# A change to a kernel

A Trainium2 kernel in Tile for eight cores. Each change is traced through the code before it is run; then its result is given, and at the end why.

## The inputs

From the reference program:

~~~python
kernel_name = 'mk_recurrent_d1_jaxref_r8_c8ed87'
~~~

The reference program's inputs, by name, type and shape, before any split over the cores:

~~~text
L0_attn_x: bfloat16 [1, 1024, 512]
L0_attn_wq: bfloat16 [512, 512]
L0_attn_bq: bfloat16 [512]
L0_attn_wk: bfloat16 [512, 128]
L0_attn_bk: bfloat16 [128]
L0_attn_wv: bfloat16 [512, 128]
L0_attn_bv: bfloat16 [128]
L0_ffn_W: bfloat16 [512, 512]
L0_ffn_b: bfloat16 [512]
L0_ffn_A: bfloat16 [8, 512, 16]
L0_ffn_B: bfloat16 [8, 16, 512]
L0_ffn_p_scores: bfloat16 [8]
~~~

## The kernel

This version passes the check below.

~~~python
import numpy as np
import concourse.bass as bass
from concourse import mybir
from concourse.replica_groups import get_cc_xor_peer_info
F32, BF, FH = mybir.dt.float32, mybir.dt.bfloat16, mybir.dt.float16
ALU = mybir.AluOpType
ACTF = mybir.ActivationFunctionType
AX = mybir.AxisListType
SHIFT = 45.0
def input_shard_spec():
    return {}
def rope_tables():
    inv = 1.0 / 10000.0 ** (np.arange(0, 16, 2, dtype=np.float32) / 16)
    ang = np.arange(1024, dtype=np.float32)[None, :] * inv[:, None]
    c8, s8 = np.cos(ang), np.sin(ang)
    c16, s16 = np.concatenate([c8, c8]), np.concatenate([-s8, s8])
    cos = np.tile(c16, (8, 1))
    sin = np.tile(s16, (8, 1))
    qt = np.tile(np.concatenate([c16, s16]), (4, 1))
    both = np.stack([cos, sin, qt], 1).astype(np.float16)
    return both
def kernel(tc, ins, outs):
    nc = tc.nc
    ins = {k: v[tuple([slice(None)] * len(v.shape))] for k, v in ins.items()}
    x = ins["L0_attn_x"][0]
    out = outs[0][0]
    wq, bq, wk, bk, wv, bv = (ins["L0_attn_" + n] for n in ("wq", "bq", "wk", "bk", "wv", "bv"))
    W, b, A, Bm, ps = (ins["L0_ffn_" + n] for n in ("W", "b", "A", "B", "p_scores"))
    tabs = rope_tables()
    tab_d = nc.inline_tensor(np.ascontiguousarray(np.concatenate([tabs, tabs], 2)), name="ropetab")
    id_d = nc.inline_tensor(np.eye(128, dtype=np.float16), name="idh")
    id32_d = nc.inline_tensor(np.eye(128, dtype=np.float32), name="idf")
    pid = nc.sync.partition_id()
    import contextlib
    with contextlib.ExitStack() as es:
        cst = es.enter_context(tc.sbuf_pool(name="cst", bufs=1))
        wrk = es.enter_context(tc.sbuf_pool(name="wrk", bufs=3))
        pp = es.enter_context(tc.sbuf_pool(name="pp", bufs=4))
        psS = es.enter_context(tc.psum_pool(name="psS", bufs=2))
        psA = es.enter_context(tc.psum_pool(name="psA", bufs=1))
        psW = es.enter_context(tc.psum_pool(name="psW", bufs=2))
        nc.scalar.preload_act_table_set("natural_log_exp_and_others")
        xs = [cst.tile([128, 512], BF, name=f"x{j}") for j in range(8)]
        tab = cst.tile([128, 3, 1024], FH, name="tab")
        for j in range(8):
            off = nc.sync.snap(((pid + j) % 8) * 128)
            nc.sync.dma_start(out=xs[j][:], in_=x[bass.ds(off, 128), :])
            if j == 1:
                o = nc.sync.snap(pid * 128)
                for t in range(3):
                    nc.sync.dma_start(out=tab[:, t, :], in_=tab_d[:, t, bass.ds(o, 1024)])
        idh = cst.tile([128, 128], FH, name="idh")
        idf = cst.tile([128, 128], F32, name="idf")
        nc.scalar.dma_start(out=idh[:], in_=id_d[:, :])
        wk_r = cst.tile([128, 5, 128], BF, name="wk_r")
        wv_r = cst.tile([128, 5, 128], BF, name="wv_r")
        wq_r = cst.tile([128, 5, 512], BF, name="wq_r")
        nc.gpsimd.memset(wk_r[:, 4, :], 0.0)
        nc.gpsimd.memset(wq_r[:, 4, :], 0.0)
        nc.gpsimd.memset(wv_r[:, 4, :], 0.0)
        bz = cst.tile([128, 512], BF, name="bz")
        nc.gpsimd.memset(bz[:], 0.0)
        ones = cst.tile([128, 128], FH, name="ones")
        nc.gpsimd.memset(ones[:], 1.0)
        nc.scalar.dma_start(out=wk_r[:, 0:4, :], in_=wk.rearrange("(c p) n -> p c n", p=128))
        nc.scalar.dma_start(out=wk_r[0:1, 4, :], in_=bk.unsqueeze(0))
        nc.scalar.dma_start(out=wq_r[:, 0:4, :], in_=wq.rearrange("(c p) n -> p c n", p=128))
        nc.scalar.dma_start(out=wq_r[0:1, 4, :], in_=bq.unsqueeze(0))
        nc.scalar.dma_start(out=wv_r[:, 0:4, :], in_=wv.rearrange("(c p) n -> p c n", p=128))
        nc.scalar.dma_start(out=wv_r[0:1, 4, :], in_=bv.unsqueeze(0))
        nc.gpsimd.dma_start(out=idf[:], in_=id32_d[:, :])
        nc.gpsimd.dma_start(out=bz[0:1, :], in_=b.unsqueeze(0))
        A_r = cst.tile([128, 4, 8, 16], BF, name="A_r")
        for c in range(4):
            nc.gpsimd.dma_start(out=A_r[:, c], in_=A[:, c * 128:(c + 1) * 128, :].rearrange("e p r -> p e r"))
        B_r = cst.tile([128, 512], BF, name="B_r")
        nc.gpsimd.dma_start(out=B_r[:], in_=Bm.rearrange("e r o -> (e r) o"))
        p_c = cst.tile([128, 1], BF, name="p_c")
        nc.gpsimd.dma_start(out=p_c[:], in_=ps.unsqueeze(1).broadcast_to([8, 16]).unsqueeze(2))
        W_r = cst.tile([128, 4, 512], BF, name="W_r")
        nc.gpsimd.dma_start(out=W_r[:], in_=W.rearrange("(c p) n -> p c n", p=128))
        wk1 = cst.tile([128, 5, 2, 4, 2, 16], BF, name="wk1")
        wk2 = cst.tile([128, 5, 2, 4, 2, 16], BF, name="wk2")
        kin = wk_r[:].rearrange("p c (g d) -> p (c g) d", d=16)
        k1 = wk1[:].rearrange("p c f j u d -> p (c f j) u d")
        k2 = wk2[:].rearrange("p c f j u d -> p (c f j) u d")
        for u in range(2):
            nc.vector.tensor_copy(out=k1[:, :, u, :], in_=kin)
            for h in range(2):
                nc.vector.tensor_copy(out=k2[:, :, u, h * 8:h * 8 + 8], in_=kin[:, :, 8 - h * 8:16 - h * 8])
        wqx = cst.tile([128, 5, 2, 4, 4, 32], BF, name="wqx")
        for r in range(4):
            qin = wq_r[:].rearrange("p c (f j r d) -> p (c f) j r d", d=16, r=4, j=4)[:, :, :, r, :]
            qx = wqx[:].rearrange("p c f r j e -> p (c f) r j e")[:, :, r]
            nc.vector.tensor_copy(out=qx[:, :, :, 0:16], in_=qin)
            for h in range(2):
                nc.vector.tensor_copy(out=qx[:, :, :, 16 + h * 8:24 + h * 8], in_=qin[:, :, :, 8 - h * 8:16 - h * 8])
        khat = cst.tile([128, 2, 1024], FH, name="khat")
        vaug = cst.tile([128, 8, 8, 32], BF, name="vaug")
        nc.gpsimd.memset(vaug[:], 0.0)
        nc.gpsimd.memset(vaug[:, :, :, 16:17], 1.0)
        xnT = [cst.tile([128, 4, 128], FH, name=f"xnT{j}") for j in range(8)]
        qh = cst.tile([128, 2, 4, 128], FH, name="qh")
        def chunk(j):
            st = wrk.tile([128, 6], F32, name="st")
            nc.vector.bn_stats(out=st[:], in_=xs[j][:])
            mv = wrk.tile([128, 2], F32, name="mv")
            nc.vector.bn_aggr(out=mv[:], in_=st[:])
            ve = wrk.tile([128, 1], F32, name="ve")
            nc.vector.tensor_scalar(out=ve[:], in0=mv[:, 1:2], scalar1=1e-5, scalar2=None, op0=ALU.add)
            lv = wrk.tile([128, 1], F32, name="lv")
            nc.scalar.activation(out=lv[:], in_=ve[:], func=ACTF.Ln)
            rs = wrk.tile([128, 1], F32, name="rs")
            nc.scalar.activation(out=rs[:], in_=lv[:], func=ACTF.Exp, scale=-0.5)
            xn = wrk.tile([128, 512], FH, name="xn")
            eng = nc.vector if j < 2 else nc.gpsimd
            nc.vector.tensor_scalar(out=xn[:], in0=xs[j][:], scalar1=mv[:, 0:1], scalar2=rs[:],
                                    op0=ALU.subtract, op1=ALU.mult)
            tp = psW.tile([128, 4, 128], FH, name="tp", tag="w")
            for c in range(4):
                nc.tensor.transpose(tp[:, c, :], xn[:, c * 128:(c + 1) * 128], idh[:])
            nc.vector.tensor_copy(out=xnT[j][:], in_=tp[:])
            kp = psW.tile([128, 2, 2, 128], F32, name="kp", tag="w")
            for v, wx in ((0, wk1), (1, wk2)):
                for f in range(2):
                    for c in range(5):
                        nc.tensor.matmul(kp[:, v, f, :], lhsT=wx[:, c, f].rearrange("p j u d -> p (j u d)"),
                                         rhs=xnT[j][:, c, :] if c < 4 else ones[:], start=c == 0, stop=c == 4)
            t1 = wrk.tile([128, 2, 128], FH, name="t1")
            t2 = wrk.tile([128, 2, 128], FH, name="t2")
            for v, t in ((0, t1), (1, t2)):
                nc.vector.tensor_tensor(out=t[:], in0=kp[:, v], op=ALU.mult,
                                        in1=tab[:, v, j * 128:(j + 1) * 128].unsqueeze(1).broadcast_to([128, 2, 128]))
            nc.gpsimd.tensor_tensor(out=khat[:, :, j * 128:(j + 1) * 128], in0=t1[:], in1=t2[:], op=ALU.add)
            vp = psW.tile([128, 128], F32, name="vp", tag="w")
            for c in range(5):
                nc.tensor.matmul(vp[:], lhsT=xnT[j][:, c, :] if c < 4 else ones[:], rhs=wv_r[:, c, :],
                                 start=c == 0, stop=c == 4)
            nc.vector.tensor_copy(out=vaug[:, j, :, 0:16], in_=vp[:].rearrange("p (g d) -> p g d", d=16))
        def qproj():
            for f in range(2):
                qp = psW.tile([128, 4, 128], F32, name="qp", tag="w")
                for r in range(4):
                    for c in range(5):
                        nc.tensor.matmul(qp[:, r, :], lhsT=wqx[:, c, f, r].rearrange("p j e -> p (j e)"),
                                         rhs=xnT[0][:, c, :] if c < 4 else ones[:], start=c == 0, stop=c == 4)
                nc.vector.tensor_tensor(out=qh[:, f], in0=qp[:], op=ALU.mult,
                                        in1=tab[:, 2, 0:128].unsqueeze(1).broadcast_to([128, 4, 128]))
        acc = [psA.tile([128, 4, 128], F32, name=f"acc{f}") for f in range(2)]
        cnt = {}
        def attn(j, f):
            for jj in range(2):
                S = psS.tile([128, 2, 512], F32, name="S")
                P = pp.tile([128, 2, 512], BF, name="P")
                for u in range(2):
                    g = jj * 2 + u
                    nc.tensor.matmul(S[:, u, :], lhsT=khat[32 * g:32 * g + 32, f, j * 128:(j + 1) * 128],
                                     rhs=qh[32 * g:32 * g + 32, f].rearrange("p r q -> p (r q)"),
                                     start=True, stop=True, tile_position=(32 * g, 0))
                nc.scalar.activation(out=P[:], in_=S[:], func=ACTF.Exp, scale=0.25, bias=nbias[:])
                for u in range(2):
                    g = jj * 2 + u
                    n = cnt.get((f, g), 0)
                    cnt[(f, g)] = n + 1
                    nc.tensor.matmul(acc[f][32 * g:32 * g + 32].rearrange("p r q -> p (r q)"),
                                     lhsT=vaug[:, j, f * 4 + g, :], rhs=P[:, u, :],
                                     start=n == 0, stop=n == 7, tile_position=(0, 32 * g))
        nbias = cst.tile([128, 1], F32, name="nbias")
        nc.vector.memset(nbias[:], -SHIFT)
        g_t = cst.tile([128, 512], F32, name="g_t")
        def ffn():
            WT = cst.tile([128, 4, 512], BF, name="WT")
            idb = cst.tile([128, 128], BF, name="idb")
            nc.vector.tensor_copy(out=idb[:], in_=idh[:])
            for c in range(4):
                wp = psW.tile([128, 512], BF, name="wp", tag="w")
                for o in range(4):
                    nc.tensor.transpose(wp[:, o * 128:(o + 1) * 128], W_r[:, o, c * 128:(c + 1) * 128], idb[:])
                nc.vector.tensor_copy(out=WT[:, c, :], in_=wp[:])
            zp = psW.tile([128, 512], F32, name="zp", tag="w")
            for c in range(5):
                nc.tensor.matmul(zp[:], lhsT=xnT[0][:, c, :] if c < 4 else ones[:],
                                 rhs=WT[:, c, :] if c < 4 else bz[:], start=c == 0, stop=c == 4)
            z = cst.tile([128, 512], F32, name="z")
            nc.vector.tensor_copy(out=z[:], in_=zp[:])
            up = psW.tile([128, 128], F32, name="up", tag="w")
            for c in range(4):
                nc.tensor.matmul(up[:], lhsT=A_r[:, c].rearrange("p e r -> p (e r)"), rhs=xnT[0][:, c, :],
                                 start=c == 0, stop=c == 3)
            uT = cst.tile([128, 128], FH, name="uT")
            nc.vector.tensor_scalar(out=uT[:], in0=up[:], scalar1=p_c[:], scalar2=None, op0=ALU.mult)
            mp = psW.tile([128, 512], F32, name="mp", tag="w")
            nc.tensor.matmul(mp[:], lhsT=uT[:], rhs=B_r[:], start=True, stop=True)
            m = cst.tile([128, 512], F32, name="m")
            nc.vector.tensor_copy(out=m[:], in_=mp[:])
            n2 = cst.tile([128, 2], F32, name="n2")
            junk = cst.tile([128, 512], F32, name="junk")
            junk2 = cst.tile([128, 512], F32, name="junk2")
            nc.vector.scalar_tensor_tensor(out=junk[:], in0=z[:], scalar=1.0, in1=z[:], op0=ALU.mult, op1=ALU.mult,
                                           accum_out=n2[:, 0:1])
            nc.vector.scalar_tensor_tensor(out=junk2[:], in0=m[:], scalar=1.0, in1=m[:], op0=ALU.mult, op1=ALU.mult,
                                           accum_out=n2[:, 1:2])
            nc.vector.tensor_scalar(out=n2[:], in0=n2[:], scalar1=1e-18, scalar2=None, op0=ALU.max)
            ln = cst.tile([128, 2], F32, name="ln")
            nc.scalar.activation(out=ln[:], in_=n2[:], func=ACTF.Ln)
            nr = cst.tile([128, 2], F32, name="nr")
            nc.scalar.activation(out=nr[:], in_=ln[:], func=ACTF.Exp, scale=0.5)
            gm = cst.tile([128, 1], F32, name="gm")
            nc.vector.tensor_scalar(out=gm[:], in0=nr[:, 1:2], scalar1=1e-6, scalar2=None, op0=ALU.add)
            nc.vector.reciprocal(out=gm[:], in_=gm[:])
            nc.vector.scalar_tensor_tensor(out=gm[:], in0=gm[:], scalar=0.5, in1=nr[:, 0:1], op0=ALU.mult, op1=ALU.mult)
            nc.vector.tensor_scalar(out=gm[:], in0=gm[:], scalar1=1.0, scalar2=None, op0=ALU.min)
            h = cst.tile([128, 512], F32, name="h")
            nc.vector.scalar_tensor_tensor(out=h[:], in0=m[:], scalar=gm[:], in1=z[:], op0=ALU.mult, op1=ALU.add)
            e = cst.tile([128, 512], F32, name="e")
            nc.scalar.activation(out=e[:], in_=h[:], func=ACTF.Exp, scale=-1.0)
            nc.vector.tensor_scalar(out=e[:], in0=e[:], scalar1=1.0, scalar2=None, op0=ALU.add)
            nc.vector.reciprocal(out=e[:], in_=e[:])
            nc.vector.tensor_tensor(out=g_t[:], in0=h[:], in1=e[:], op=ALU.mult)
        ob = [cst.tile([128, 256], BF, name=f"ob{f}") for f in range(2)]
        def fin(f):
            ac = cst.tile([128, 4, 128], F32, name=f"ac{f}")
            nc.vector.tensor_copy(out=ac[:], in_=acc[f][:])
            T = psW.tile([128, 4, 4, 32], F32, name="T", tag="w")
            for r in range(4):
                nc.tensor.transpose(T[:, r].rearrange("q j e -> q (j e)"), ac[:, r, :], idf[:])
            rc = cst.tile([128, 4, 4], F32, name=f"rc{f}")
            nc.vector.reciprocal(out=rc[:].unsqueeze(3), in_=T[:, :, :, 16:17])
            s = cst.tile([128, 4, 4, 16], F32, name=f"s{f}")
            nc.vector.tensor_tensor(out=s[:], in0=T[:, :, :, 0:16].rearrange("q r j d -> q j r d"),
                                    in1=rc[:].rearrange("q r j -> q j r").unsqueeze(3).broadcast_to([128, 4, 4, 16]), op=ALU.mult)
            s2 = s[:].rearrange("q j r d -> q (j r d)")
            nc.vector.tensor_tensor(out=s2, in0=s2, in1=g_t[:, f * 256:(f + 1) * 256], op=ALU.mult)
            nc.vector.tensor_tensor(out=ob[f][:], in0=s2, in1=xs[0][:, f * 256:(f + 1) * 256], op=ALU.add)
        rcv = [cst.tile([128, 7, 256], BF, name=f"rcv{f}") for f in range(2)]
        for f in range(2):
            nc.gpsimd.memset(rcv[f][:], 0.0)
        def gather(f, tcc):
            for arm in tc.SwitchCoreId([mybir.EngineType.Pool], n=128):
                rank = arm.logical % 8
                if rank == 0:
                    tcc.wait_entry_barrier(synchronizes=[rcv[f][:]])
                    n = 0
                    for r in range(1, 8):
                        n += mask(arm.logical - rank + r, r).peer_dma_mask.bit_count()
                    tcc.wait_inc(tcc.sems[f], n, acquire=[rcv[f][:]])
                else:
                    p = mask(arm.logical, rank)
                    tcc.remote_dma(rcv[f][:, rank - 1, :], ob[f][:], remote_sem=tcc.sems[f], pid=p.peer_pid,
                                   routing_id=p.peer_routing_id, dma_engine_mask=p.peer_dma_mask)
            nc.sync.dma_start(out=out[0:128, f * 256:(f + 1) * 256], in_=ob[f][:])
            nc.sync.dma_start(out=out[128:1024, f * 256:(f + 1) * 256].rearrange("(s p) c -> p s c", p=128),
                              in_=rcv[f][:])
        def mask(logical, rank):
            return get_cc_xor_peer_info(logical, rank)
        chunk(0)
        qproj()
        for j in range(8):
            if j + 1 < 8:
                chunk(j + 1)
            attn(j, 0)
            attn(j, 1)
            if j == 2:
                ffn()
        fin(0)
        fin(1)
        with tc.collective(replica_groups=[list(range(8))], shared_outs=[r[:] for r in rcv], sems=2) as tcc:
            gather(0, tcc)
            gather(1, tcc)
~~~

## The check

Each version is built for the chip and then run in the instruction-level simulator with its race detector on. The run must end, and the outputs must be finite and agree with the reference within bounds. A version can fail by a data race, a semaphore race, a deadlock, NaN or inf, wrong values, a read of memory that it has not written, or a refusal by the build. The simulator fills memory that was never written with NaN and refuses most reads of bytes that still belong to an earlier tile. Tile gives a tile its slot at its first write; tiles of one tag take their slots in the order in which the code first writes them, while other ready work may be reordered; a deadlock over slots is found when the kernel is built. The race detector takes semaphore waits and drains, with what follows from them, as order. Queue order serves between TensorE's matmuls and transposes, except in the row-tile case below; on another engine it does not order a compute instruction's write after an earlier compute instruction's read, whatever the distance. It also counts as data races, when nothing orders them, two engines on one PSUM bank and 32-partition quadrant, reads included; two matmuls from different row tiles of one tiling mode into one bank and quadrant; and two Pool instructions in which different Q7 cores both read or both write the same 16 partitions, the cores being counted from each operand's start partition. A wait on an engine's compute instruction covers its earlier compute instructions. Most reads of SBUF or PSUM bytes last written under another tensor's name are refused, padding included.

## Change 1, to the kernel above

~~~diff
--- before.py
+++ after.py
@@ -1,3 +1,4 @@
+import contextlib
 import numpy as np
 import concourse.bass as bass
 from concourse import mybir
@@ -5,7 +6,7 @@
 F32, BF, FH = mybir.dt.float32, mybir.dt.bfloat16, mybir.dt.float16
 ALU = mybir.AluOpType
 ACTF = mybir.ActivationFunctionType
-AX = mybir.AxisListType
+ET = mybir.EngineType
 SHIFT = 45.0
 def input_shard_spec():
     return {}
@@ -13,12 +14,8 @@
     inv = 1.0 / 10000.0 ** (np.arange(0, 16, 2, dtype=np.float32) / 16)
     ang = np.arange(1024, dtype=np.float32)[None, :] * inv[:, None]
     c8, s8 = np.cos(ang), np.sin(ang)
-    c16, s16 = np.concatenate([c8, c8]), np.concatenate([-s8, s8])
-    cos = np.tile(c16, (8, 1))
-    sin = np.tile(s16, (8, 1))
-    qt = np.tile(np.concatenate([c16, s16]), (4, 1))
-    both = np.stack([cos, sin, qt], 1).astype(np.float16)
-    return both
+    cs = np.concatenate([c8, c8, -s8, s8]).astype(np.float16)
+    return np.tile(cs, (4, 1)), np.ascontiguousarray(cs.T)
 def kernel(tc, ins, outs):
     nc = tc.nc
     ins = {k: v[tuple([slice(None)] * len(v.shape))] for k, v in ins.items()}
@@ -26,244 +23,356 @@
     out = outs[0][0]
     wq, bq, wk, bk, wv, bv = (ins["L0_attn_" + n] for n in ("wq", "bq", "wk", "bk", "wv", "bv"))
     W, b, A, Bm, ps = (ins["L0_ffn_" + n] for n in ("W", "b", "A", "B", "p_scores"))
-    tabs = rope_tables()
-    tab_d = nc.inline_tensor(np.ascontiguousarray(np.concatenate([tabs, tabs], 2)), name="ropetab")
+    ktab_np, qtab_np = rope_tables()
+    ktab_d = nc.inline_tensor(ktab_np, name="ktab")
+    qtab_d = nc.inline_tensor(qtab_np, name="qtab")
     id_d = nc.inline_tensor(np.eye(128, dtype=np.float16), name="idh")
     id32_d = nc.inline_tensor(np.eye(128, dtype=np.float32), name="idf")
-    pid = nc.sync.partition_id()
-    import contextlib
     with contextlib.ExitStack() as es:
         cst = es.enter_context(tc.sbuf_pool(name="cst", bufs=1))
         wrk = es.enter_context(tc.sbuf_pool(name="wrk", bufs=3))
-        pp = es.enter_context(tc.sbuf_pool(name="pp", bufs=4))
+        pp = es.enter_context(tc.sbuf_pool(name="pp", bufs=5))
         psS = es.enter_context(tc.psum_pool(name="psS", bufs=2))
         psA = es.enter_context(tc.psum_pool(name="psA", bufs=1))
         psW = es.enter_context(tc.psum_pool(name="psW", bufs=2))
+        es.enter_context(tc.manual_schedule(engines={ET.PE, ET.Activation, ET.DVE, ET.Pool, ET.SP}))
+        def sb(shape, dt, name):
+            return cst.tile(shape, dt, name=name)
+        xs = [sb([128, 512], BF, f"x{j}") for j in range(8)]
+        ktab = sb([128, 1024], FH, "ktab_s")
+        qtab = sb([128, 32], FH, "qtab_s")
+        idh = sb([128, 128], FH, "idh_s")
+        idf = sb([128, 128], F32, "idf_s")
+        wk_r = sb([128, 4, 128], BF, "wk_r")
+        wv_r = sb([128, 4, 128], BF, "wv_r")
+        wq_r = sb([128, 4, 512], BF, "wq_r")
+        bqb = sb([1, 2, 512], BF, "bqb")
+        bkr = sb([1, 128], BF, "bkr")
+        bvb = sb([128, 128], BF, "bvb")
+        W_r = sb([128, 4, 512], BF, "W_r")
+        A_r = sb([128, 4, 8, 16], BF, "A_r")
+        B_r = sb([128, 512], BF, "B_r")
+        p_c = sb([128, 1], BF, "p_c")
+        nc.scalar.dma_start(out=wk_r[:], in_=wk.rearrange("(c p) n -> p c n", p=128))
+        wq_v = wq.rearrange("(c p) n -> p c n", p=128)
+        nc.scalar.dma_start(out=wq_r[:], in_=wq_v)
         nc.scalar.preload_act_table_set("natural_log_exp_and_others")
-        xs = [cst.tile([128, 512], BF, name=f"x{j}") for j in range(8)]
-        tab = cst.tile([128, 3, 1024], FH, name="tab")
-        for j in range(8):
-            off = nc.sync.snap(((pid + j) % 8) * 128)
-            nc.sync.dma_start(out=xs[j][:], in_=x[bass.ds(off, 128), :])
-            if j == 1:
-                o = nc.sync.snap(pid * 128)
-                for t in range(3):
-                    nc.sync.dma_start(out=tab[:, t, :], in_=tab_d[:, t, bass.ds(o, 1024)])
-        idh = cst.tile([128, 128], FH, name="idh")
-        idf = cst.tile([128, 128], F32, name="idf")
-        nc.scalar.dma_start(out=idh[:], in_=id_d[:, :])
-        wk_r = cst.tile([128, 5, 128], BF, name="wk_r")
-        wv_r = cst.tile([128, 5, 128], BF, name="wv_r")
-        wq_r = cst.tile([128, 5, 512], BF, name="wq_r")
-        nc.gpsimd.memset(wk_r[:, 4, :], 0.0)
-        nc.gpsimd.memset(wq_r[:, 4, :], 0.0)
-        nc.gpsimd.memset(wv_r[:, 4, :], 0.0)
-        bz = cst.tile([128, 512], BF, name="bz")
-        nc.gpsimd.memset(bz[:], 0.0)
-        ones = cst.tile([128, 128], FH, name="ones")
+        for arm in tc.SwitchCoreId([ET.SP], n=128):
+            rank = arm.logical % 8
+            def lx(j):
+                g = (rank + j) % 8
+                nc.sync.dma_start(out=xs[j][:], in_=x[g * 128:(g + 1) * 128, :])
+            o = rank * 128
+            lx(0)
+            nc.sync.dma_start(out=idh[:], in_=id_d[:, :])
+            nc.sync.dma_start(out=qtab[:], in_=qtab_d[o:o + 128, :])
+            nc.sync.dma_start(out=ktab[:, 0:1024 - o], in_=ktab_d[:, o:1024])
+            lx(1)
+            nc.sync.dma_start(out=wv_r[:], in_=wv.rearrange("(c p) n -> p c n", p=128))
+            if o:
+                nc.sync.dma_start(out=ktab[:, 1024 - o:1024], in_=ktab_d[:, 0:o])
+            for j in range(2, 8):
+                lx(j)
+        warm = sb([128, 512], BF, "warm")
+        nc.gpsimd.memset(warm[:], 0.0)
+        ones = sb([1, 128], FH, "ones")
         nc.gpsimd.memset(ones[:], 1.0)
-        nc.scalar.dma_start(out=wk_r[:, 0:4, :], in_=wk.rearrange("(c p) n -> p c n", p=128))
-        nc.scalar.dma_start(out=wk_r[0:1, 4, :], in_=bk.unsqueeze(0))
-        nc.scalar.dma_start(out=wq_r[:, 0:4, :], in_=wq.rearrange("(c p) n -> p c n", p=128))
-        nc.scalar.dma_start(out=wq_r[0:1, 4, :], in_=bq.unsqueeze(0))
-        nc.scalar.dma_start(out=wv_r[:, 0:4, :], in_=wv.rearrange("(c p) n -> p c n", p=128))
-        nc.scalar.dma_start(out=wv_r[0:1, 4, :], in_=bv.unsqueeze(0))
-        nc.gpsimd.dma_start(out=idf[:], in_=id32_d[:, :])
-        nc.gpsimd.dma_start(out=bz[0:1, :], in_=b.unsqueeze(0))
-        A_r = cst.tile([128, 4, 8, 16], BF, name="A_r")
+        nc.gpsimd.dma_start(out=bqb[:, 0], in_=bq.unsqueeze(0))
+        nc.gpsimd.dma_start(out=bkr[:], in_=bk.unsqueeze(0))
+        vaug = sb([128, 8, 8, 32], BF, "vaug")
+        nc.gpsimd.memset(vaug[:, :, :, 16:32], 0.0)
+        nc.gpsimd.memset(vaug[:, :, :, 16:17], 1.0)
+        nc.gpsimd.dma_start(out=bqb[:, 1], in_=b.unsqueeze(0))
+        nc.gpsimd.dma_start(out=W_r[:], in_=W.rearrange("(c p) n -> p c n", p=128))
         for c in range(4):
             nc.gpsimd.dma_start(out=A_r[:, c], in_=A[:, c * 128:(c + 1) * 128, :].rearrange("e p r -> p e r"))
-        B_r = cst.tile([128, 512], BF, name="B_r")
         nc.gpsimd.dma_start(out=B_r[:], in_=Bm.rearrange("e r o -> (e r) o"))
-        p_c = cst.tile([128, 1], BF, name="p_c")
         nc.gpsimd.dma_start(out=p_c[:], in_=ps.unsqueeze(1).broadcast_to([8, 16]).unsqueeze(2))
-        W_r = cst.tile([128, 4, 512], BF, name="W_r")
-        nc.gpsimd.dma_start(out=W_r[:], in_=W.rearrange("(c p) n -> p c n", p=128))
-        wk1 = cst.tile([128, 5, 2, 4, 2, 16], BF, name="wk1")
-        wk2 = cst.tile([128, 5, 2, 4, 2, 16], BF, name="wk2")
-        kin = wk_r[:].rearrange("p c (g d) -> p (c g) d", d=16)
-        k1 = wk1[:].rearrange("p c f j u d -> p (c f j) u d")
-        k2 = wk2[:].rearrange("p c f j u d -> p (c f j) u d")
-        for u in range(2):
-            nc.vector.tensor_copy(out=k1[:, :, u, :], in_=kin)
+        nc.gpsimd.dma_start(out=idf[:], in_=id32_d[:, :])
+        nc.gpsimd.dma_start(out=bvb[:], in_=bv.unsqueeze(0).broadcast_to([128, 128]))
+        wps = psW.tile([128, 512], F32, name="wps", tag="w")
+        for i in range(9):
+            nc.tensor.matmul(wps[:], lhsT=warm[:, 0:128], rhs=warm[:], start=True, stop=True)
+        wkx = sb([128, 4, 2, 4, 2, 16], BF, "wkx")
+        bkx = sb([1, 2, 4, 2, 16], BF, "bkx")
+        def expand(eng, dst, src):
+            eng(out=dst[:, :, 0, :], in_=src)
             for h in range(2):
-                nc.vector.tensor_copy(out=k2[:, :, u, h * 8:h * 8 + 8], in_=kin[:, :, 8 - h * 8:16 - h * 8])
-        wqx = cst.tile([128, 5, 2, 4, 4, 32], BF, name="wqx")
-        for r in range(4):
-            qin = wq_r[:].rearrange("p c (f j r d) -> p (c f) j r d", d=16, r=4, j=4)[:, :, :, r, :]
-            qx = wqx[:].rearrange("p c f r j e -> p (c f) r j e")[:, :, r]
-            nc.vector.tensor_copy(out=qx[:, :, :, 0:16], in_=qin)
-            for h in range(2):
-                nc.vector.tensor_copy(out=qx[:, :, :, 16 + h * 8:24 + h * 8], in_=qin[:, :, :, 8 - h * 8:16 - h * 8])
-        khat = cst.tile([128, 2, 1024], FH, name="khat")
-        vaug = cst.tile([128, 8, 8, 32], BF, name="vaug")
-        nc.gpsimd.memset(vaug[:], 0.0)
-        nc.gpsimd.memset(vaug[:, :, :, 16:17], 1.0)
-        xnT = [cst.tile([128, 4, 128], FH, name=f"xnT{j}") for j in range(8)]
-        qh = cst.tile([128, 2, 4, 128], FH, name="qh")
-        def chunk(j):
+                eng(out=dst[:, :, 1, h * 8:h * 8 + 8], in_=src[:, :, 8 - h * 8:16 - h * 8])
+        def act_copy(out, in_):
+            nc.scalar.activation(out=out, in_=in_, func=ACTF.Copy)
+        expand(act_copy, wkx[:].rearrange("p c f j u d -> p (c f j) u d"), wk_r[:].rearrange("p c (g d) -> p (c g) d", d=16))
+        khat = sb([128, 2, 1024], FH, "khat")
+        xnT = [sb([128, 4, 128], FH, f"xnT{j}") for j in range(8)]
+        xn = [sb([128, 512], FH, f"xn{j}") for j in range(8)]
+        mv = sb([128, 8, 2], F32, "mv")
+        lv = sb([128, 8], F32, "lv")
+        rs = sb([128, 8], F32, "rs")
+        epsb = sb([128, 1], F32, "epsb")
+        shb = sb([128, 1], F32, "shb")
+        nc.vector.memset(epsb[:], 1e-5)
+        nc.vector.memset(shb[:], -SHIFT)
+        def stats(j):
             st = wrk.tile([128, 6], F32, name="st")
             nc.vector.bn_stats(out=st[:], in_=xs[j][:])
-            mv = wrk.tile([128, 2], F32, name="mv")
-            nc.vector.bn_aggr(out=mv[:], in_=st[:])
-            ve = wrk.tile([128, 1], F32, name="ve")
-            nc.vector.tensor_scalar(out=ve[:], in0=mv[:, 1:2], scalar1=1e-5, scalar2=None, op0=ALU.add)
-            lv = wrk.tile([128, 1], F32, name="lv")
-            nc.scalar.activation(out=lv[:], in_=ve[:], func=ACTF.Ln)
-            rs = wrk.tile([128, 1], F32, name="rs")
-            nc.scalar.activation(out=rs[:], in_=lv[:], func=ACTF.Exp, scale=-0.5)
-            xn = wrk.tile([128, 512], FH, name="xn")
-            eng = nc.vector if j < 2 else nc.gpsimd
-            nc.vector.tensor_scalar(out=xn[:], in0=xs[j][:], scalar1=mv[:, 0:1], scalar2=rs[:],
+            nc.vector.bn_aggr(out=mv[:, j], in_=st[:])
+        def rstd(a, z):
+            nc.scalar.activation(out=lv[:, a:z], in_=mv[:, a:z, 1], func=ACTF.Ln, bias=epsb[:])
+            nc.scalar.activation(out=rs[:, a:z], in_=lv[:, a:z], func=ACTF.Exp, scale=-0.5)
+        def norm(j):
+            nc.vector.tensor_scalar(out=xn[j][:], in0=xs[j][:], scalar1=mv[:, j, 0:1], scalar2=rs[:, j:j + 1],
                                     op0=ALU.subtract, op1=ALU.mult)
+        def T(j):
             tp = psW.tile([128, 4, 128], FH, name="tp", tag="w")
             for c in range(4):
-                nc.tensor.transpose(tp[:, c, :], xn[:, c * 128:(c + 1) * 128], idh[:])
+                nc.tensor.transpose(tp[:, c, :], xn[j][:, c * 128:(c + 1) * 128], idh[:])
             nc.vector.tensor_copy(out=xnT[j][:], in_=tp[:])
-            kp = psW.tile([128, 2, 2, 128], F32, name="kp", tag="w")
-            for v, wx in ((0, wk1), (1, wk2)):
-                for f in range(2):
-                    for c in range(5):
-                        nc.tensor.matmul(kp[:, v, f, :], lhsT=wx[:, c, f].rearrange("p j u d -> p (j u d)"),
-                                         rhs=xnT[j][:, c, :] if c < 4 else ones[:], start=c == 0, stop=c == 4)
-            t1 = wrk.tile([128, 2, 128], FH, name="t1")
-            t2 = wrk.tile([128, 2, 128], FH, name="t2")
-            for v, t in ((0, t1), (1, t2)):
-                nc.vector.tensor_tensor(out=t[:], in0=kp[:, v], op=ALU.mult,
-                                        in1=tab[:, v, j * 128:(j + 1) * 128].unsqueeze(1).broadcast_to([128, 2, 128]))
-            nc.gpsimd.tensor_tensor(out=khat[:, :, j * 128:(j + 1) * 128], in0=t1[:], in1=t2[:], op=ALU.add)
+        def K(j, halves=(0, 1), kp=None):
+            kp = kp or psW.tile([128, 2, 128], F32, name="kp", tag="w")
+            for f in halves:
+                for c in range(4):
+                    nc.tensor.matmul(kp[:, f, :], lhsT=wkx[:, c, f].rearrange("p j u d -> p (j u d)"),
+                                     rhs=xnT[j][:, c, :], start=c == 0, stop=c == 3)
+            for f in halves:
+                nc.vector.scalar_tensor_tensor(out=khat[:, f, j * 128:(j + 1) * 128], in0=kp[:, f], scalar=bkc[:, f:f + 1],
+                                               in1=ktab[:, j * 128:(j + 1) * 128], op0=ALU.add, op1=ALU.mult)
+            return kp
+        def V(j, act=False):
             vp = psW.tile([128, 128], F32, name="vp", tag="w")
-            for c in range(5):
-                nc.tensor.matmul(vp[:], lhsT=xnT[j][:, c, :] if c < 4 else ones[:], rhs=wv_r[:, c, :],
-                                 start=c == 0, stop=c == 4)
-            nc.vector.tensor_copy(out=vaug[:, j, :, 0:16], in_=vp[:].rearrange("p (g d) -> p g d", d=16))
-        def qproj():
-            for f in range(2):
-                qp = psW.tile([128, 4, 128], F32, name="qp", tag="w")
-                for r in range(4):
-                    for c in range(5):
-                        nc.tensor.matmul(qp[:, r, :], lhsT=wqx[:, c, f, r].rearrange("p j e -> p (j e)"),
-                                         rhs=xnT[0][:, c, :] if c < 4 else ones[:], start=c == 0, stop=c == 4)
-                nc.vector.tensor_tensor(out=qh[:, f], in0=qp[:], op=ALU.mult,
-                                        in1=tab[:, 2, 0:128].unsqueeze(1).broadcast_to([128, 4, 128]))
-        acc = [psA.tile([128, 4, 128], F32, name=f"acc{f}") for f in range(2)]
-        cnt = {}
-        def attn(j, f):
-            for jj in range(2):
-                S = psS.tile([128, 2, 512], F32, name="S")
-                P = pp.tile([128, 2, 512], BF, name="P")
-                for u in range(2):
-                    g = jj * 2 + u
-                    nc.tensor.matmul(S[:, u, :], lhsT=khat[32 * g:32 * g + 32, f, j * 128:(j + 1) * 128],
-                                     rhs=qh[32 * g:32 * g + 32, f].rearrange("p r q -> p (r q)"),
-                                     start=True, stop=True, tile_position=(32 * g, 0))
-                nc.scalar.activation(out=P[:], in_=S[:], func=ACTF.Exp, scale=0.25, bias=nbias[:])
-                for u in range(2):
-                    g = jj * 2 + u
-                    n = cnt.get((f, g), 0)
-                    cnt[(f, g)] = n + 1
-                    nc.tensor.matmul(acc[f][32 * g:32 * g + 32].rearrange("p r q -> p (r q)"),
-                                     lhsT=vaug[:, j, f * 4 + g, :], rhs=P[:, u, :],
-                                     start=n == 0, stop=n == 7, tile_position=(0, 32 * g))
-        nbias = cst.tile([128, 1], F32, name="nbias")
-        nc.vector.memset(nbias[:], -SHIFT)
-        g_t = cst.tile([128, 512], F32, name="g_t")
-        def ffn():
-            WT = cst.tile([128, 4, 512], BF, name="WT")
-            idb = cst.tile([128, 128], BF, name="idb")
-            nc.vector.tensor_copy(out=idb[:], in_=idh[:])
-            for c in range(4):
-                wp = psW.tile([128, 512], BF, name="wp", tag="w")
-                for o in range(4):
-                    nc.tensor.transpose(wp[:, o * 128:(o + 1) * 128], W_r[:, o, c * 128:(c + 1) * 128], idb[:])
-                nc.vector.tensor_copy(out=WT[:, c, :], in_=wp[:])
+            for c in range(4):
+                nc.tensor.matmul(vp[:], lhsT=xnT[j][:, c, :], rhs=wv_r[:, c, :], start=c == 0, stop=c == 3)
+            (act_copy if act else nc.vector.tensor_copy)(out=vaug[:, j, :, 0:16], in_=vp[:].rearrange("p (g d) -> p g d", d=16))
+        qh = sb([128, 2, 4, 128], FH, "qh")
+        qr = sb([128, 2, 4, 4, 2, 2, 8], FH, "qr")
+        def qbias(f, qp):
+            nc.tensor.matmul(qp[:, f * 256:(f + 1) * 256], lhsT=ones[:], rhs=bqb[:, 0, f * 256:(f + 1) * 256],
+                             start=True, stop=False)
+        def qmm(f, qp):
+            for c in range(4):
+                nc.tensor.matmul(qp[:, f * 256:(f + 1) * 256], lhsT=xnT[0][:, c, :], rhs=wq_r[:, c, f * 256:(f + 1) * 256],
+                                 start=False, stop=c == 3)
+        def qrope(f, qp):
+            qv = qp[:, f * 256:(f + 1) * 256].rearrange("p (h d) -> p h d", d=16)
+            t1 = wrk.tile([128, 4, 4, 16], FH, name="t1")
+            t2 = wrk.tile([128, 4, 4, 16], FH, name="t2")
+            cosb = qtab[:, 0:16].unsqueeze(1).broadcast_to([128, 16, 16])
+            nc.vector.tensor_tensor(out=t1[:].rearrange("p j r d -> p (j r) d"), in0=qv, in1=cosb, op=ALU.mult)
+            t2v = t2[:].rearrange("p j r d -> p (j r) d")
+            for h in range(2):
+                sinb = qtab[:, 16 + h * 8:24 + h * 8].unsqueeze(1).broadcast_to([128, 16, 8])
+                nc.vector.tensor_tensor(out=t2v[:, :, h * 8:h * 8 + 8], in0=qv[:, :, 8 - h * 8:16 - h * 8], in1=sinb, op=ALU.mult)
+            o = qr[:, f].rearrange("p r j u h e -> p r j u (h e)")
+            for u in range(2):
+                nc.vector.tensor_tensor(out=o[:, :, :, u], in0=t1[:].rearrange("p j r d -> p r j d"),
+                                        in1=t2[:].rearrange("p j r d -> p r j d"), op=ALU.add)
+        def qT(f, pool, tag):
+            qt = pool.tile([128, 4, 128], FH, name=f"qt{f}", tag=tag)
+            for r in range(4):
+                nc.tensor.transpose(qt[:, r, :], qr[:, f, r].rearrange("p j u h e -> p (j u h e)"), idh[:])
+            nc.vector.tensor_copy(out=qh[:, f], in_=qt[:])
+        order = [(j, f) for j in range(6) for f in range(2)] + [(6, 0), (7, 0), (6, 1), (7, 1)]
+        units = [(j, f, jj) for j, f in order for jj in range(2)]
+        acc = {}
+        Sb, Pb = {}, {}
+        def QK(i):
+            j, f, jj = units[i]
+            S = Sb[i] = psS.tile([128, 2, 512], F32, name="S")
+            for u in range(2):
+                g = jj * 2 + u
+                nc.tensor.matmul(S[:, u, :], lhsT=khat[32 * g:32 * g + 32, f, j * 128:(j + 1) * 128],
+                                 rhs=qh[32 * g:32 * g + 32, f].rearrange("p r q -> p (r q)"),
+                                 start=True, stop=True, tile_position=(32 * g, 0))
+        def EXP(i):
+            P = Pb[i] = pp.tile([128, 2, 512], BF, name="P")
+            nc.scalar.activation(out=P[:], in_=Sb[i][:], func=ACTF.Exp, scale=0.25, bias=shb[:])
+        seen = {}
+        def PV(i):
+            j, f, jj = units[i]
+            if f not in acc:
+                acc[f] = psA.tile([128, 4, 128], F32, name=f"acc{f}", tag=f"a{f}")
+            for u in range(2):
+                g = jj * 2 + u
+                n = seen.get((f, g), 0)
+                seen[(f, g)] = n + 1
+                nc.tensor.matmul(acc[f][32 * g:32 * g + 32].rearrange("p r q -> p (r q)"),
+                                 lhsT=vaug[:, j, f * 4 + g, :], rhs=Pb[i][:, u, :],
+                                 start=n == 0, stop=n == 7, tile_position=(0, 32 * g))
+        g_t = sb([128, 512], F32, "g_t")
+        xg = sb([128, 512], F32, "xg")
+        WT = sb([128, 4, 512], BF, "WT")
+        z = sb([128, 512], F32, "z")
+        m = sb([128, 512], F32, "m")
+        uT = sb([128, 128], FH, "uT")
+        idb = sb([128, 128], BF, "idb")
+        def wT(c):
+            wp = psW.tile([128, 512], BF, name="wp", tag="w")
+            for o in range(4):
+                nc.tensor.transpose(wp[:, o * 128:(o + 1) * 128], W_r[:, o, c * 128:(c + 1) * 128], idb[:])
+            nc.vector.tensor_copy(out=WT[:, c, :], in_=wp[:])
+        def ffz():
             zp = psW.tile([128, 512], F32, name="zp", tag="w")
-            for c in range(5):
-                nc.tensor.matmul(zp[:], lhsT=xnT[0][:, c, :] if c < 4 else ones[:],
-                                 rhs=WT[:, c, :] if c < 4 else bz[:], start=c == 0, stop=c == 4)
-            z = cst.tile([128, 512], F32, name="z")
+            for c in range(4):
+                nc.tensor.matmul(zp[:], lhsT=xnT[0][:, c, :], rhs=WT[:, c, :], start=c == 0, stop=False)
+            nc.tensor.matmul(zp[:], lhsT=ones[:], rhs=bqb[:, 1], start=False, stop=True)
             nc.vector.tensor_copy(out=z[:], in_=zp[:])
+        def ffu():
             up = psW.tile([128, 128], F32, name="up", tag="w")
             for c in range(4):
                 nc.tensor.matmul(up[:], lhsT=A_r[:, c].rearrange("p e r -> p (e r)"), rhs=xnT[0][:, c, :],
                                  start=c == 0, stop=c == 3)
-            uT = cst.tile([128, 128], FH, name="uT")
             nc.vector.tensor_scalar(out=uT[:], in0=up[:], scalar1=p_c[:], scalar2=None, op0=ALU.mult)
+        def ffm():
             mp = psW.tile([128, 512], F32, name="mp", tag="w")
             nc.tensor.matmul(mp[:], lhsT=uT[:], rhs=B_r[:], start=True, stop=True)
-            m = cst.tile([128, 512], F32, name="m")
             nc.vector.tensor_copy(out=m[:], in_=mp[:])
-            n2 = cst.tile([128, 2], F32, name="n2")
-            junk = cst.tile([128, 512], F32, name="junk")
-            junk2 = cst.tile([128, 512], F32, name="junk2")
+        fs = {}
+        def ffn1():
+            n2 = sb([128, 2], F32, "n2")
+            junk = sb([128, 512], F32, "junk")
             nc.vector.scalar_tensor_tensor(out=junk[:], in0=z[:], scalar=1.0, in1=z[:], op0=ALU.mult, op1=ALU.mult,
                                            accum_out=n2[:, 0:1])
-            nc.vector.scalar_tensor_tensor(out=junk2[:], in0=m[:], scalar=1.0, in1=m[:], op0=ALU.mult, op1=ALU.mult,
+            nc.vector.scalar_tensor_tensor(out=junk[:], in0=m[:], scalar=1.0, in1=m[:], op0=ALU.mult, op1=ALU.mult,
                                            accum_out=n2[:, 1:2])
             nc.vector.tensor_scalar(out=n2[:], in0=n2[:], scalar1=1e-18, scalar2=None, op0=ALU.max)
-            ln = cst.tile([128, 2], F32, name="ln")
-            nc.scalar.activation(out=ln[:], in_=n2[:], func=ACTF.Ln)
-            nr = cst.tile([128, 2], F32, name="nr")
-            nc.scalar.activation(out=nr[:], in_=ln[:], func=ACTF.Exp, scale=0.5)
-            gm = cst.tile([128, 1], F32, name="gm")
+            ln = sb([128, 2], F32, "ln")
+            nr = sb([128, 2], F32, "nr")
+            fs.update(n2=n2, ln=ln, nr=nr)
+        def ffn2():
+            nc.scalar.activation(out=fs["ln"][:], in_=fs["n2"][:], func=ACTF.Ln)
+            nc.scalar.activation(out=fs["nr"][:], in_=fs["ln"][:], func=ACTF.Exp, scale=0.5)
+        def ffn3():
+            nr = fs["nr"]
+            gm = sb([128, 1], F32, "gm")
             nc.vector.tensor_scalar(out=gm[:], in0=nr[:, 1:2], scalar1=1e-6, scalar2=None, op0=ALU.add)
             nc.vector.reciprocal(out=gm[:], in_=gm[:])
             nc.vector.scalar_tensor_tensor(out=gm[:], in0=gm[:], scalar=0.5, in1=nr[:, 0:1], op0=ALU.mult, op1=ALU.mult)
             nc.vector.tensor_scalar(out=gm[:], in0=gm[:], scalar1=1.0, scalar2=None, op0=ALU.min)
-            h = cst.tile([128, 512], F32, name="h")
+            h = fs["h"] = sb([128, 512], F32, "h")
             nc.vector.scalar_tensor_tensor(out=h[:], in0=m[:], scalar=gm[:], in1=z[:], op0=ALU.mult, op1=ALU.add)
-            e = cst.tile([128, 512], F32, name="e")
-            nc.scalar.activation(out=e[:], in_=h[:], func=ACTF.Exp, scale=-1.0)
+        def ffn4():
+            e = fs["e"] = sb([128, 512], F32, "e")
+            nc.scalar.activation(out=e[:], in_=fs["h"][:], func=ACTF.Exp, scale=-1.0)
+        def ffn5():
+            e, h = fs["e"], fs["h"]
             nc.vector.tensor_scalar(out=e[:], in0=e[:], scalar1=1.0, scalar2=None, op0=ALU.add)
-            nc.vector.reciprocal(out=e[:], in_=e[:])
+            for q in range(4):
+                sl = slice(q * 128, (q + 1) * 128)
+                nc.vector.reciprocal(out=e[:, sl], in_=e[:, sl])
             nc.vector.tensor_tensor(out=g_t[:], in0=h[:], in1=e[:], op=ALU.mult)
-        ob = [cst.tile([128, 256], BF, name=f"ob{f}") for f in range(2)]
+            gv = g_t[:].rearrange("p (g r d) -> p g r d", r=4, d=16)
+            bb = bvb[:].rearrange("p (g d) -> p g d", d=16)
+            xv = xg[:].rearrange("p (g r d) -> p g r d", r=4, d=16)
+            for r in range(4):
+                nc.gpsimd.tensor_tensor(out=xv[:, :, r], in0=gv[:, :, r], in1=bb, op=ALU.mult)
+            nc.gpsimd.tensor_tensor(out=xg[:], in0=xg[:], in1=xs[0][:], op=ALU.add)
+        ob = [sb([128, 256], BF, f"ob{f}") for f in range(2)]
+        rcv = [sb([128, 7, 256], BF, f"rcv{f}") for f in range(2)]
         def fin(f):
-            ac = cst.tile([128, 4, 128], F32, name=f"ac{f}")
+            ac = sb([128, 4, 128], F32, f"ac{f}")
             nc.vector.tensor_copy(out=ac[:], in_=acc[f][:])
-            T = psW.tile([128, 4, 4, 32], F32, name="T", tag="w")
+            Tt = psW.tile([128, 4, 4, 32], F32, name="T", tag="w")
             for r in range(4):
-                nc.tensor.transpose(T[:, r].rearrange("q j e -> q (j e)"), ac[:, r, :], idf[:])
-            rc = cst.tile([128, 4, 4], F32, name=f"rc{f}")
-            nc.vector.reciprocal(out=rc[:].unsqueeze(3), in_=T[:, :, :, 16:17])
-            s = cst.tile([128, 4, 4, 16], F32, name=f"s{f}")
-            nc.vector.tensor_tensor(out=s[:], in0=T[:, :, :, 0:16].rearrange("q r j d -> q j r d"),
+                nc.tensor.transpose(Tt[:, r].rearrange("q j e -> q (j e)"), ac[:, r, :], idf[:])
+            rc = sb([128, 4, 4], F32, f"rc{f}")
+            nc.vector.reciprocal(out=rc[:].unsqueeze(3), in_=Tt[:, :, :, 16:17])
+            s = sb([128, 4, 4, 16], F32, f"s{f}")
+            nc.vector.tensor_tensor(out=s[:], in0=Tt[:, :, :, 0:16].rearrange("q r j d -> q j r d"),
                                     in1=rc[:].rearrange("q r j -> q j r").unsqueeze(3).broadcast_to([128, 4, 4, 16]), op=ALU.mult)
             s2 = s[:].rearrange("q j r d -> q (j r d)")
             nc.vector.tensor_tensor(out=s2, in0=s2, in1=g_t[:, f * 256:(f + 1) * 256], op=ALU.mult)
-            nc.vector.tensor_tensor(out=ob[f][:], in0=s2, in1=xs[0][:, f * 256:(f + 1) * 256], op=ALU.add)
-        rcv = [cst.tile([128, 7, 256], BF, name=f"rcv{f}") for f in range(2)]
-        for f in range(2):
-            nc.gpsimd.memset(rcv[f][:], 0.0)
+            nc.vector.tensor_tensor(out=ob[f][:], in0=s2, in1=xg[:, f * 256:(f + 1) * 256], op=ALU.add)
         def gather(f, tcc):
-            for arm in tc.SwitchCoreId([mybir.EngineType.Pool], n=128):
+            for arm in tc.SwitchCoreId([ET.Pool], n=128):
                 rank = arm.logical % 8
                 if rank == 0:
                     tcc.wait_entry_barrier(synchronizes=[rcv[f][:]])
                     n = 0
                     for r in range(1, 8):
-                        n += mask(arm.logical - rank + r, r).peer_dma_mask.bit_count()
+                        n += get_cc_xor_peer_info(arm.logical - rank + r, r).peer_dma_mask.bit_count()
                     tcc.wait_inc(tcc.sems[f], n, acquire=[rcv[f][:]])
                 else:
-                    p = mask(arm.logical, rank)
+                    p = get_cc_xor_peer_info(arm.logical, rank)
                     tcc.remote_dma(rcv[f][:, rank - 1, :], ob[f][:], remote_sem=tcc.sems[f], pid=p.peer_pid,
                                    routing_id=p.peer_routing_id, dma_engine_mask=p.peer_dma_mask)
             nc.sync.dma_start(out=out[0:128, f * 256:(f + 1) * 256], in_=ob[f][:])
             nc.sync.dma_start(out=out[128:1024, f * 256:(f + 1) * 256].rearrange("(s p) c -> p s c", p=128),
                               in_=rcv[f][:])
-        def mask(logical, rank):
-            return get_cc_xor_peer_info(logical, rank)
-        chunk(0)
-        qproj()
-        for j in range(8):
-            if j + 1 < 8:
-                chunk(j + 1)
-            attn(j, 0)
-            attn(j, 1)
-            if j == 2:
-                ffn()
-        fin(0)
-        fin(1)
+        stats(0)
+        rstd(0, 1)
+        norm(0)
+        qp = psA.tile([128, 512], F32, name="qp", tag="a1")
+        qbias(0, qp)
+        expand(nc.vector.tensor_copy, bkx[:].rearrange("p f j u d -> p (f j) u d"), bkr[:].rearrange("p (g d) -> p g d", d=16))
+        bkp = psA.tile([128, 2], F32, name="bkp", tag="a0")
+        for f in range(2):
+            nc.tensor.matmul(bkp[:, f:f + 1], lhsT=bkx[:, f].rearrange("p j u d -> p (j u d)"), rhs=ones[:, 0:1],
+                             start=True, stop=True)
+        bkc = sb([128, 2], F32, "bkc")
+        act_copy(bkc[:], bkp[:])
+        T(0)
+        qmm(0, qp)
+        kp0 = psW.tile([128, 2, 128], F32, name="kp", tag="w")
+        qrope(0, qp)
+        K(0, (0,), kp0)
+        qT(0, psA, "a0")
+        QK(0)
+        QK(1)
+        qbias(1, qp)
+        qmm(1, qp)
+        stats(1)
+        rstd(1, 2)
+        K(0, (1,), kp0)
+        EXP(0)
+        qrope(1, qp)
+        V(0)
+        EXP(1)
+        qT(1, psW, "w")
+        norm(1)
+        T(1)
+        QK(2)
+        QK(3)
+        K(1)
+        PV(0)
+        PV(1)
+        V(1)
+        pieces = {}
+        def at(i, *fns):
+            pieces.setdefault(i, []).extend(fns)
+        at(2, lambda: stats(2), lambda: rstd(2, 3), lambda: norm(2), lambda: T(2))
+        at(4, lambda: K(2), lambda: stats(3), lambda: stats(4))
+        at(5, lambda: rstd(3, 5), lambda: norm(3))
+        at(6, lambda: V(2), lambda: T(3), lambda: norm(4), lambda: stats(5), lambda: stats(6))
+        at(7, lambda: rstd(5, 7), lambda: norm(5), lambda: norm(6))
+        at(8, lambda: K(3), lambda: stats(7))
+        at(9, lambda: rstd(7, 8), lambda: norm(7))
+        at(10, lambda: V(3), lambda: T(4), lambda: nc.vector.tensor_copy(out=idb[:], in_=idh[:]))
+        at(11, lambda: wT(0))
+        at(12, lambda: K(4))
+        at(13, lambda: wT(1))
+        at(14, lambda: V(4), lambda: T(5))
+        at(15, lambda: wT(2))
+        at(16, lambda: K(5))
+        at(17, lambda: wT(3))
+        at(18, lambda: V(5), lambda: T(6))
+        at(19, lambda: ffu())
+        at(20, lambda: K(6), lambda: T(7))
+        at(21, lambda: ffz())
+        at(22, lambda: K(7), lambda: V(6))
+        at(23, lambda: ffm(), lambda: ffn1())
+        at(24, lambda: V(7), ffn2, ffn3)
+        at(25, ffn4, ffn5)
         with tc.collective(replica_groups=[list(range(8))], shared_outs=[r[:] for r in rcv], sems=2) as tcc:
-            gather(0, tcc)
+            for i in range(2, 32):
+                EXP(i)
+                if i + 2 < 32:
+                    QK(i + 2)
+                if i % 2 == 1:
+                    PV(i - 1)
+                    PV(i)
+                for fn in pieces.get(i, []):
+                    fn()
+                if i == 28:
+                    fin(0)
+                    gather(0, tcc)
+            fin(1)
             gather(1, tcc)
~~~

### Trace

1. Hunks in order.
 - Imports and tables: `rope_tables` returns a key table [128,1024] and a query table [1024,32].
 - Pools: `pp` goes from 4 to 5 slots, and `manual_schedule` covers five engines.
 - Loads: x and the tables come through `SwitchCoreId([ET.SP])`. Biases leave the fifth weight slab for `bqb`, `bkr`, `bvb`; `ones` shrinks to [1,128].
 - Projections: `wkx` replaces `wk1`/`wk2`. q is projected once, roped, doubled and transposed.
 - PSUM tags: a1 holds `qp` then `acc1`; a0 holds `bkp`, `qt0`, `acc0`; w holds the rest apart from `S`.
 - Attention is split into QK, EXP and PV over 32 units. The ffn is cut into `pieces`.
 - The loop moves inside `tc.collective`, and the memsets of `vaug[...,0:16]` and `rcv` are gone.

2. PSUM total. `psS` takes 2 x 4 KiB (4 banks), `psA` takes a0 and a1 (2 banks), `psW` takes 2 banks. That is 8 of 8, so it fits.

3. Table values. `cs` has rows c16 then s16, tiled 4 times, so partition (j u d) holds cos at u=0 and sin at u=1. `expand` puts k at u=0 and the half-swapped k at u=1. For h=0, destination 0:8 takes source 8:16 and meets -s8; for h=1, 8:16 takes 0:8 and meets +s8. Each group of 32 khat rows is k·cos followed by swapped-k·sin. `qr` writes t1+t2 at both u, so the 32-row contraction gives roped q times roped k. The head order (f j r d) is kept by `p r j d`.

4. Rotation. For rank 3, o=384: `ktab[:, 0:640]` takes columns 384:1024, and `ktab[:, 640:1024]` takes 0:384. Chunk j=5 is g=0, at ktab columns 640:768, which are positions 0:128. Rank 0 skips the second DMA, but its first writes all 1024 columns. Every arm writes every byte later read. The arms differ by one DMA; the join is Tile's work, as its semaphores are. The old gather tied slot `rank - 1` to logical rank while x used `pid`, and the order came out right, so the two ranks agree.

5. Biases. K adds `bkc[:, f:f+1]` before multiplying by `ktab`; `bkc` comes from `bkx` times `ones[:, 0:1]`, in (j u d) order. The operands are legal: in0 in PSUM, in1 and scalar in SBUF. The v bias passes through the normalised weighted sum, so output = s·g + (bv·g + x). `xg` forms that bracket from SBUF only, which Pool requires.

6. Accumulation bits in `qp`. `qbias(0)` uses `start=True` on columns 0:256 and `qmm(0)` adds with `start=False`. `qbias(1)` clears the whole bank's bits, as the Trainium skill's PSUM page says, but group 0 has finished and clearing touches bits, not data. The `bkp` matmuls between them are in a0. In `kp`, half 0 ends at c=3 before half 1 starts. Each `acc` quadrant has its own zero region, and n runs 0 to 7 over j=0..7. All sums survive.

7. Could the fixed order starve a slot? Tag w: `wps`, `tp`, `kp0`, `vp`, `qt1`, `tp`, and so on. `kp0` stays live across `qT(0)`, `QK(0)`, `QK(1)`, `qbias(1)`, `qmm(1)`; none of these takes w, since `qT(0, psA, "a0")` uses a0. a0: `bkp` is last read by `act_copy(bkc[:], bkp[:])` before `qt0`; `qt0` is copied to `qh` before `PV(0)` writes `acc0`. a1: `qrope(1)` reads `qp` last, and `acc1` is first written by PV(2) at i=3. Every slot's releaser stands earlier in program order, so no cycle forms.

8. Unit loop. S slot i%2: `EXP(i)` precedes `QK(i + 2)`, so the reader precedes the writer. At i=2, QK(4) needs khat j=1, from K(1) before the loop. At i=14, QK(16) needs K(4), done at 12. At i=22, QK(24) needs K(6), done at 20. At i=24, QK(26) needs K(7), done at 22. PV: V(4) at 14 precedes PV(16) at 17; V(7) at 24 precedes PV(26) at 27. In written order, `pp` holds at most two live tiles.

9. Piece order. norm(4) at 6 needs rstd(3,5) at 5 and stats(4) at 4. norm(5) and norm(6) at 7 need stats at 6 and rstd earlier in 7. `idb` at 10 precedes wT(0) at 11; wT(3) at 17 precedes ffz at 21; ffu at 19 precedes ffm at 23; ffn1 to ffn5 run from 23 to 25. fin(0) at 28 follows PV(27), the last unit of f=0. Nothing is read before its writer.

10. Row tiles and banks. QK for g=0,1 writes S[:,0] and S[:,1], separate banks; g=2,3 goes to the other slot. The K=1 bias matmuls use only the first rows, so no second row tile of that mode meets them in the bank. PV tiles differ in column position. DVE or ACT against PE on one bank is ordered by Tile's dependencies, which manual issue order does not remove.

11. `vaug`: 16:32 gets zeros, 16 gets ones, and 0:16 is written by V(j) for all eight groups. Every byte of a `lhsT` is written.

12. `rcv`: the memset to 0.0 has gone. On rank 0, seven remote writes fill `rcv[f][:, 0..6, :]`, and `wait_inc(..., acquire=[rcv[f][:]])` stands before the output DMA. On ranks 1 to 7 nothing writes `rcv`, yet `in_=rcv[f][:]` is still copied to rows 128:1024, so NaN fill reaches those cores' own `out`. Does the check see it? In the passing version those cores stored zeros for the other seven row blocks, which cannot match a reference; the compared output must be rank 0's. Whether a plain DMA copy of unwritten bytes on another rank is itself flagged is not settled by the printed lines. The risk stays open.

13. Pool and collective. The Pool work of ffn5 (i=25) stands before `gather(0)` at 28, so rank 0's wait holds back no local producer; of local data, senders need only `ob[0]`. `gather(1)` follows `fin(1)`. SP output DMAs come after all loads. No cross-core cycle appears.

14. Weighing. Arithmetic, slots, order and banks all close. The riskiest access is the read of `rcv` on ranks 1 to 7; on the compared rank, `acquire=[rcv[f][:]]` after seven full writes closes it. If the unused ranks are inspected, NaN would be met first. The forecast is a pass, with that doubt.

Verdict before the run: it passes the check (chance of passing: 62 in 100).

### Result

The version read memory that it had not written, or went out of bounds.

~~~text
concourse.bass_interp.WorkerFailure: Worker process crashed during simulation: 8 (exit code 1)
Worker 8 raised RuntimeError: Attempt to read data for sbuf tensor rcv0_1857 (id: 66) accessed memory that's uninitialized
~~~

## Trying a fix

Step 12 left this open. The message refuses a read of `rcv0_1857`, tile `rcv0`, as uninitialized; the `in_=rcv[f][:]` store meets it on ranks 1 to 7. Both `rcv` tiles need their zero fill before the collective, because both are stored.

~~~diff
--- before.py
+++ after.py
@@ -268,4 +268,6 @@
         ob = [sb([128, 256], BF, f"ob{f}") for f in range(2)]
         rcv = [sb([128, 7, 256], BF, f"rcv{f}") for f in range(2)]
+        for f in range(2):
+            nc.gpsimd.memset(rcv[f][:], 0.0)
         def fin(f):
             ac = sb([128, 4, 128], F32, f"ac{f}")
~~~

The two Pool memsets write every byte of both tiles on every rank, before `tc.collective` opens, as in the passing version, whose entry barrier kept the fill ahead of the peers' writes. No space is added. Pool does the fills early, with no wait on a tile. The remaining risk is a second fault in the later `fin(1)` and `gather(1)`, or a race or wrong values reported only when the run ends. Chance of passing: 85 in 100.

The patched version passed the check.

The pass confirms that unwritten `rcv` bytes were the fault and that nothing behind them fails the check; the patched version was not run on a chip. The patch cures the fault: every byte that the store reads is now written. It gives up the change's removal of the two fills, which rank 0 did not need, since seven sends cover its slices. Storing `rcv` only in rank 0's arm would be another place, untested.

## Why change 1 failed

The rule is the check's own: a DMA's read of SBUF bytes that the version has not written fails it, on whichever core runs the read. Before the change, `nc.gpsimd.memset(rcv[f][:], 0.0)` gave the bytes a writer on every rank. The restored zeros reach rows that are evidently not compared. A chip (not run) would copy whatever bytes lay there into those rows: only the checker objects.

The trace in hindsight. Step 12 reached the place and let it go. It held that whether the copy "is itself flagged is not settled by the printed lines". It is settled: the check lists "a read of memory that it has not written" as a failure, and does not limit that to the compared core. The step weighed whether NaN would be compared, when the read itself is refused. Step 14 then closed the risk for rank 0 only.

Step 13 spoke of "rank 0's wait" on Pool; by default `wait_inc` executes nothing and holds no engine, and later accesses to the acquired buffer wait. Its conclusion stands for that better reason. The order found in steps 8 and 9 holds in the patched version's pass.

To carry over. When a change removes an initialising memset from a receive buffer, list for each rank who writes those bytes before every read that the rank runs; a core that receives nothing still runs a read placed outside the rank arms.
